# Pairwise kernel interactions of 32 embedded fields, followed by dense layers

A Trainium2 kernel in raw Bass, and a series of changes to it. Each change is traced through the code, then its result is given.

The gpsimd queue gathers embedding rows into the eight-slot ring `gathered`; the tensor engine transposes each chunk of two fields into `tp_ps`, and the scalar engine copies it into `x_sb` and `own_sb`. The first chunk is instead picked by one-hot matmuls. For each of 124 groups the tensor engine multiplies pair kernels from `k_sb` with `x_sb` into the three-slot `t_ps`, the vector engine multiplies by the partner fields into `prod`, and selector matmuls sum over the embedding into `sum_ps`, which the scalar engine keeps as four windows in `pair_sums`. Dense layers then use the weights loaded by the `LATE` transfers. Every crossing between queues is ordered by a semaphore count.

## The inputs

The reference program's inputs, by name, type and shape:

~~~text
dense_ctx: float32 [512, 16]
ids: int32 [512, 32]
tbl_0: float32 [1250, 64]
tbl_1: float32 [1250, 64]
tbl_2: float32 [12500, 64]
tbl_3: float32 [1250, 64]
tbl_4: float32 [12500, 64]
tbl_5: float32 [1250, 64]
tbl_6: float32 [12500, 64]
tbl_7: float32 [1250, 64]
tbl_8: float32 [1000, 64]
tbl_9: float32 [12500, 64]
tbl_10: float32 [125000, 64]
tbl_11: float32 [1250, 64]
tbl_12: float32 [1250, 64]
tbl_13: float32 [12500, 64]
tbl_14: float32 [12500, 64]
tbl_15: float32 [125000, 64]
tbl_16: float32 [1250, 64]
tbl_17: float32 [1000, 64]
tbl_18: float32 [1250, 64]
tbl_19: float32 [125000, 64]
tbl_20: float32 [1250, 64]
tbl_21: float32 [1000, 64]
tbl_22: float32 [1250, 64]
tbl_23: float32 [12500, 64]
tbl_24: float32 [1250, 64]
tbl_25: float32 [1250, 64]
tbl_26: float32 [1250, 64]
tbl_27: float32 [1250, 64]
tbl_28: float32 [1250, 64]
tbl_29: float32 [1250, 64]
tbl_30: float32 [1250, 64]
tbl_31: float32 [1250, 64]
W_top1: float32 [272, 512]
b_top1: float32 [512]
W_top2: float32 [512, 256]
b_top2: float32 [256]
W_top3: float32 [256, 1]
L0_rec_kernel: float32 [64, 496, 64]
L0_rec_W: float32 [256, 496]
L0_rec_b: float32 [256]
~~~

## The kernel

This version passes the check below.

~~~python
from contextlib import ExitStack
import concourse.bass as bass
from concourse import mybir
F32 = mybir.dt.float32
U32 = mybir.dt.uint32
I32 = mybir.dt.int32
ALU = mybir.AluOpType
ACT = mybir.ActivationFunctionType
P = 128
BATCH = 512
FIELDS = 32
EMB = 64
D1 = 256
CTX = 16
H1, H2 = 512, 256
BT = BATCH // P
CHUNKS = FIELDS // 2
SET = 4
FIRST_FIELDS = [8, 17]
FIELD = FIRST_FIELDS + [f for f in range(FIELDS) if f not in FIRST_FIELDS]
V_ROWS = 125
PER = 8
RUN = 4
IOTA = 10
OH_RING = 8
GROUP = []
for c in range(CHUNKS):
    across = [(c, False, [[(i, 2 * c), (i, 2 * c + 1)] for i in (2 * a, 2 * a + 1)]) for a in range(c)]
    within = [(c, True, [[(2 * a + 1, 2 * a), (2 * a + 2, 2 * a + 3)] for a in (c - 3, c - 1)])] if c % SET == SET - 1 else []
    at = (1 - len(GROUP)) % RUN
    GROUP += across[:at] + within + across[at:]
GROUPS = len(GROUP)
NT = 2 * GROUPS
WITHIN = [g for g in range(GROUPS) if GROUP[g][1]]
FIRST_GROUP = [min(g for g in range(GROUPS) if GROUP[g][0] == c) if c else 0 for c in range(CHUNKS)]
BLOCK, BLOCK_OF = [], []
for g, (_, within, tiles) in enumerate(GROUP):
    BLOCK_OF.append(len(BLOCK))
    if within:
        BLOCK.append(((2 * g + 1, (1, ), tiles[1][1][0]), (2 * g, (0, ), tiles[0][0][0])))
        BLOCK.append(((2 * g, (1, ), tiles[0][1][0]), (2 * g + 1, (0, ), tiles[1][0][0])))
    else:
        BLOCK.append(((2 * g, (0, 1), tiles[0][0][0]), (2 * g + 1, (0, 1), tiles[1][0][0])))
BLOCKS = len(BLOCK)
KS = 8
SLICES = BLOCKS // KS
MATRICES = [BLOCK[s * KS + k][half] for s in range(SLICES) for half in range(2) for k in range(KS)]
NM = len(MATRICES)
FIRST_CHUNK = [min(GROUP[g][0] for g in range(GROUPS) if BLOCK_OF[g] >= s * KS) for s in range(SLICES)]
COLS = 4
SLOTS = 16
WINS = -(-NT // (COLS * SLOTS))
REDUCES = NT // COLS
CTX_ROWS = 96
K_EARLY = 4
DMA_ROWS = 112
T_RING = 3
PROD_RING = RUN + 2
G_RING = 8
LEAD = 3
HALF = BATCH // 2
def pair_index(i, j):
    return i * FIELDS - i * (i + 1) // 2 + (j - i - 1)
def reduced_after(g):
    return range(max(0, (g - RUN - 1) // 2), (g - 1) // 2) if g % RUN == 1 else range(0)
def plan():
    steps, chunks = [], 0
    for g in range(GROUPS):
        while chunks < CHUNKS and (chunks < 2 or g >= FIRST_GROUP[chunks] - min(LEAD, (chunks - 1) // 2)):
            steps.append(("fill", chunks))
            chunks += 1
        steps.append(("group", g))
    return steps
def build(nc, ids, ids_t, iota, pick, tables, kern, w_pairs, b_int, ctx_rows, w_ctx_rows, w1, b1, w2, b2, w3, ident, selector, out):
    steps = plan()
    with ExitStack() as ctx:
        def sb(name, shape, dt=F32):
            return ctx.enter_context(nc.sbuf_tensor(name, shape, dt))
        def sem(name):
            return ctx.enter_context(nc.semaphore(name))
        ids_sb = sb("ids_sb", [P, BT, FIELDS], U32)
        ids_bc = sb("ids_bc", [P, 2, BATCH], I32)
        iota_sb = sb("iota_sb", list(iota.shape))
        table_sb = sb("table_sb", [V_ROWS, 2, PER, EMB])
        one_hot = sb("one_hot", [V_ROWS, OH_RING, BATCH])
        gathered = sb("gathered", [P, G_RING, BT, 2 * EMB])
        x_sb = sb("x_sb", [P, CHUNKS, BATCH])
        own_sb = sb("own_sb", [P, SET // 2, BATCH])
        k_sb = sb("k_sb", [P, BLOCKS, P])
        prod = sb("prod", [P, PROD_RING, 2, BATCH])
        pair_sums = sb("pair_sums", [P, WINS, BATCH])
        ident_sb = sb("ident_sb", [P, P])
        sel_sb = sb("sel_sb", [P, 2 * 32 - 2])
        w_pairs_sb = sb("w_pairs_sb", [P, WINS, D1])
        ctx_sb = sb("ctx_sb", [P, BATCH])
        w_ctx_sb = sb("w_ctx_sb", [P, H1])
        w1_sb = sb("w1_sb", [P, D1 // P, H1])
        w2_sb = sb("w2_sb", [P, H1 // P, H2])
        w3_sb = sb("w3_sb", [P, H2 // P])
        w3_wide = sb("w3_wide", [P, H2 // P, 32])
        b_int_sb = sb("b_int_sb", [P, D1 // P])
        b1_sb = sb("b1_sb", [P, H1 // P])
        b2_sb = sb("b2_sb", [P, H2 // P])
        y_sb = sb("y_sb", [P, P])
        z_sb = own_sb[:, 0:2]
        h1_sb = prod[:, 0:2].rearrange("p a b n -> p (a b) n")
        h2_sb = prod[:, 2]
        t_ps = ctx.enter_context(nc.psum_tensor("t_ps", [P, T_RING, 2, BATCH], F32))
        tp_ps = ctx.enter_context(nc.psum_tensor("tp_ps", [P, BATCH], F32))
        sum_ps = ctx.enter_context(nc.psum_tensor("sum_ps", [P, BATCH], F32))
        z_ps = [tp_ps[:], t_ps[:, (GROUPS - 3) % T_RING, 1, :]]
        y_ps = t_ps[:, (GROUPS - 3) % T_RING, 0, 0:P]
        h1_ps = [t_ps[:, g % T_RING, h, :] for g in (GROUPS - 2, GROUPS - 1) for h in range(2)]
        h2_ps = [[bank[:, 0:HALF] for bank in banks] for banks in ((sum_ps, tp_ps), h1_ps[0:2])]
        ids_in = sem("ids_in")
        iota_in = sem("iota_in")
        picks_in = [sem(f"picks_in{f}") for f in range(2)]
        ident_in = sem("ident_in")
        late_in = sem("late_in")
        w3_cleared = sem("w3_cleared")
        w3_ready = sem("w3_ready")
        k_in = [sem(f"k_in{s}") for s in range(SLICES)]
        rows_in = [sem(f"rows_in{r}") for r in range(G_RING)]
        one_hot_ready = sem("one_hot_ready")
        one_hot_used = sem("one_hot_used")
        filled = sem("filled")
        x_ready = sem("x_ready")
        t_ready = sem("t_ready")
        prod_ready = sem("prod_ready")
        prod_used = sem("prod_used")
        window_kept = sem("window_kept")
        z_done = sem("z_done")
        z_kept_a = sem("z_kept_a")
        z_kept_v = sem("z_kept_v")
        h1_done = sem("h1_done")
        h1_kept_a = sem("h1_kept_a")
        h1_kept_v = sem("h1_kept_v")
        h2_done = sem("h2_done")
        h2_kept_a = sem("h2_kept_a")
        h2_kept_v = sem("h2_kept_v")
        y_done = sem("y_done")
        y_kept = sem("y_kept")
        stored = sem("stored")
        block = ctx.enter_context(nc.Block())
        LATE = [(w_pairs_sb[:], w_pairs), (w1_sb[:], w1[0:D1].rearrange("(k p) n -> p k n", p=P)),
                (w2_sb[:], w2.rearrange("(k p) n -> p k n", p=P)), (ctx_sb[0:CTX_ROWS], ctx_rows),
                (ctx_sb[CTX_ROWS:CTX_ROWS + CTX], ctx_rows[0:CTX]), (w_ctx_sb[0:CTX_ROWS], w_ctx_rows),
                (w_ctx_sb[CTX_ROWS:CTX_ROWS + CTX], w_ctx_rows[0:CTX]),
                (w3_sb[:], w3), (b_int_sb[:], b_int), (b1_sb[:], b1), (b2_sb[:], b2)]
        n_late = 16 * len(LATE)
        @block.sync
        def _(sp):
            sp.dma_start(ids_sb[:], ids.bitcast(U32).rearrange("(t p) f -> p t f", p=P)).then_inc(ids_in, 16)
            for f in range(2):
                field = FIRST_FIELDS[f]
                sp.dma_start(ids_bc[:, f, :], ids_t[field:field + 1, :].broadcast_to([P, BATCH])).then_inc(picks_in[f], 16)
            sp.dma_start(ident_sb[:], ident).then_inc(ident_in, 16)
            sp.dma_start(sel_sb[:], selector).then_inc(ident_in, 16)
            for s in range(SLICES):
                if s == 1:
                    sp.wait_ge(one_hot_ready, 2 * PER)
                if s == K_EARLY:
                    sp.wait_ge(filled, 3)
                    for dst, src in LATE:
                        sp.dma_start(dst, src).then_inc(late_in, 16)
                if s >= K_EARLY:
                    sp.wait_ge(filled, max(1, FIRST_CHUNK[s] - 3))
                for half in range(2):
                    n = (2 * s + half) * KS * P
                    sp.dma_start(k_sb[half * EMB:(half + 1) * EMB, KS * s:KS * (s + 1), :].rearrange("p g m -> p (g m)"),
                                 kern[:, n:n + KS * P]).then_inc(k_in[s], 16)
            sp.wait_ge(y_kept, 1)
            sp.dma_start(out.rearrange("(t n) a -> t (n a)", t=BT), y_sb[::32, :]).then_inc(stored, 16)
            sp.wait_ge(stored, 16)
        @block.gpsimd
        def _(pool):
            pool.memset(w3_wide[:], 0.0).then_inc(w3_cleared, 1)
            pool.wait_ge(ids_in, 16)
            for n in range(CHUNKS - 1):
                if n >= G_RING:
                    pool.wait_ge(filled, n - G_RING + 2)
                for f in range(2):
                    field = FIELD[2 * (n + 1) + f]
                    for t in range(BT):
                        pool.indirect_dma_start(
                            gathered[:, n % G_RING, t, f * EMB:(f + 1) * EMB], None, tables[field],
                            bass.IndirectOffsetOnAxis(ap=ids_sb[:, t, field:field + 1], axis=0),
                        ).then_inc(rows_in[n % G_RING], 16)
        @block.tensor
        def _(pe):
            def pick_rows():
                for r in range(PER):
                    for f in range(2):
                        pe.wait_ge(one_hot_ready, 2 * r + f + 1)
                        mm = pe.matmul(tp_ps[f * EMB:(f + 1) * EMB, :], table_sb[:, f, r, :],
                                       one_hot[:, (2 * r + f) % OH_RING, :], start=(r == 0), stop=(r == PER - 1))
                        mm.then_inc(filled if 2 * r + f == 2 * PER - 1 else one_hot_used, 1)
            def turn(c):
                n = c - 1
                if n == 0:
                    pe.wait_ge(ident_in, 32)
                pe.wait_ge(x_ready, 2 * c)
                pe.wait_ge(rows_in[n % G_RING], 2 * BT * 16 * (n // G_RING + 1))
                for t in range(BT):
                    mm = pe.transpose(tp_ps[:, t * P:(t + 1) * P], gathered[:, n % G_RING, t], ident_sb[:])
                mm.then_inc(filled, 1)
            def products(g):
                c, within, tiles = GROUP[g]
                k = BLOCK_OF[g]
                for s in range(SLICES):
                    if k <= s * KS < k + 1 + within:
                        pe.wait_ge(k_in[s], 32)
                if g >= T_RING:
                    pe.wait_ge(prod_ready, g - T_RING + 1)
                if g == FIRST_GROUP[c]:
                    pe.wait_ge(x_ready, 2 * (c + 1))
                t = t_ps[:, g % T_RING]
                low, high = slice(0, EMB), slice(EMB, P)
                if not within:
                    a = tiles[0][0][0] // 2
                    pe.matmul(t[:, 0, :], k_sb[low, k, :], x_sb[low, a, :], start=True, stop=True)
                    pe.matmul(t[:, 1, :], k_sb[high, k, :], x_sb[high, a, :], start=True, stop=True).then_inc(t_ready, 1)
                    return
                a = c - SET + 1
                pe.matmul(t[low, 0, :], k_sb[high, k, low], x_sb[high, a, :], start=True, stop=True)
                pe.matmul(t[high, 1, :], k_sb[low, k, high], x_sb[low, a + 3, :], start=True, stop=True)
                for q in reduced_after(g):
                    reduce(q)
                pe.matmul(t[low, 1, :], k_sb[high, k + 1, low], x_sb[high, a + 2, :], start=True, stop=True)
                pe.matmul(t[high, 0, :], k_sb[low, k + 1, high], x_sb[low, a + 1, :], start=True,
                          stop=True).then_inc(t_ready, 1)
            def reduce(q):
                w, k = q // SLOTS, q % SLOTS
                pe.wait_ge(prod_ready, 2 * q + 2)
                if k == 0 and w >= 1:
                    pe.wait_ge(window_kept, w)
                for j in range(COLS):
                    t = COLS * q + j
                    mm = pe.matmul(sum_ps[32 * j:32 * j + 32, :], sel_sb[:, 30 - 2 * k:62 - 2 * k],
                                   prod[:, (t // 2) % PROD_RING, t % 2, :], start=(k == 0),
                                   stop=(k == SLOTS - 1 or q == REDUCES - 1), tile_position=(0, 32 * j))
                mm.then_inc(prod_used, 1)
            def z_of(m, wins):
                for w in wins:
                    mm = pe.matmul(z_ps[m], w_pairs_sb[:, w, m * P:(m + 1) * P], pair_sums[:, w, :],
                                   start=(w == 0), stop=(w == WINS - 1))
                return mm
            for kind, n in steps:
                if kind == "fill":
                    if n:
                        turn(n)
                    else:
                        pick_rows()
                else:
                    products(n)
                    for q in reduced_after(n) if n not in WITHIN else ():
                        reduce(q)
            pe.wait_ge(late_in, n_late)
            pe.wait_ge(window_kept, WINS - 1)
            z_of(0, range(WINS - 1))
            pe.wait_ge(prod_ready, GROUPS - 2)
            z_of(1, range(WINS - 1))
            for q in range(REDUCES - RUN // 2, REDUCES):
                reduce(q)
            for n in range(H1 // P):
                rows = slice(32 * n, 32 * n + CTX)
                pe.matmul(h1_ps[n], w_ctx_sb[rows, n * P:(n + 1) * P], ctx_sb[rows, :], start=True, stop=False)
            pe.wait_ge(window_kept, WINS)
            for m in range(2):
                z_of(m, [WINS - 1]).then_inc(z_done, 1)
            for m in range(2):
                pe.wait_ge((z_kept_a, z_kept_v)[m], 1)
                for n in range(H1 // P):
                    mm = pe.matmul(h1_ps[n], w1_sb[:, m, n * P:(n + 1) * P], z_sb[:, m, :], start=False, stop=(m == 1))
                    if m == 1:
                        mm.then_inc(h1_done, 1)
            for half in range(2):
                part = slice(half * HALF, (half + 1) * HALF)
                for m in range(H1 // P):
                    if half == 0:
                        pe.wait_ge((h1_kept_a, h1_kept_v)[m % 2], m // 2 + 1)
                    for n in range(H2 // P):
                        mm = pe.matmul(h2_ps[half][n], w2_sb[:, m, n * P:(n + 1) * P], h1_sb[:, m, part],
                                       start=(m == 0), stop=(m == H1 // P - 1))
                        if m == H1 // P - 1:
                            mm.then_inc(h2_done, 1)
            pe.wait_ge(w3_ready, 1)
            for half in range(2):
                pe.wait_ge(h2_kept_a, half + 1)
                pe.wait_ge(h2_kept_v, half + 1)
                for m in range(H2 // P):
                    for t in (2 * half, 2 * half + 1):
                        mm = pe.matmul(y_ps[32 * t:32 * t + 32, :], w3_wide[:, m, :], h2_sb[:, m, t * P:(t + 1) * P],
                                       start=(m == 0), stop=(m == H2 // P - 1), tile_position=(0, 32 * t))
            mm.then_inc(y_done, 1)
        @block.scalar
        def _(act):
            for rows in (slice(0, DMA_ROWS), slice(DMA_ROWS, V_ROWS)):
                act.dma_start(iota_sb[rows], iota[rows]).then_inc(iota_in, 16)
            for f in range(2):
                table = tables[FIRST_FIELDS[f]].rearrange("(p r) e -> p (r e)", r=PER)
                for rows in (slice(0, DMA_ROWS), slice(DMA_ROWS, V_ROWS)):
                    act.dma_start(table_sb[rows, f].rearrange("p r e -> p (r e)"), table[rows]).then_inc(picks_in[f], 16)
            def keep_window(w):
                act.wait_ge(prod_used, min(SLOTS * (w + 1), REDUCES))
                act.copy(pair_sums[:, w, :], sum_ps[:]).then_inc(window_kept, 1)
            for kind, n in steps:
                if kind == "fill":
                    act.wait_ge(filled, n + 1)
                    act.copy(x_sb[:, n, :], tp_ps[:]).then_inc(x_ready, 1)
                    rows = slice(n % 2 * EMB, (n % 2 + 1) * EMB)
                    if n >= SET and n % SET == 0:
                        act.wait_ge(prod_ready, WITHIN[n // SET - 1] + 1)
                    act.copy(own_sb[rows, n % SET // 2, :], tp_ps[rows, :]).then_inc(x_ready, 1)
                else:
                    for q in reduced_after(n):
                        if q % SLOTS == SLOTS - 1:
                            keep_window(q // SLOTS)
            keep_window(WINS - 1)
            act.wait_ge(late_in, n_late)
            act.wait_ge(w3_cleared, 1)
            act.copy(w3_wide[:, :, 0:1], w3_sb[:].rearrange("p (m a) -> p m a", a=1)).then_inc(w3_ready, 1)
            act.wait_ge(z_done, 1)
            act.activation(z_sb[:, 0, :], z_ps[0], ACT.Identity, bias=b_int_sb[:, 0:1]).then_inc(z_kept_a, 1)
            for m in (0, 2):
                act.wait_ge(h1_done, m + 1)
                act.activation(h1_sb[:, m, :], h1_ps[m], ACT.Relu, bias=b1_sb[:, m:m + 1]).then_inc(h1_kept_a, 1)
            for half in range(2):
                part = slice(half * HALF, (half + 1) * HALF)
                act.wait_ge(h2_done, 2 * half + 1)
                act.activation(h2_sb[:, 0, part], h2_ps[half][0], ACT.Relu, bias=b2_sb[:, 0:1]).then_inc(h2_kept_a, 1)
            act.wait_ge(y_done, 1)
            act.copy(y_sb[:], y_ps).then_inc(y_kept, 1)
        @block.vector
        def _(dve):
            dve.wait_ge(iota_in, 32)
            for n in range(2 * PER):
                r, f = n // 2, n % 2
                if r == 0:
                    dve.wait_ge(picks_in[f], 48)
                if n >= OH_RING:
                    dve.wait_ge(one_hot_used, n - OH_RING + 1)
                dve.tensor_scalar(one_hot[:, n % OH_RING, :], ids_bc[0:V_ROWS, f, :], iota_sb[:, IOTA + r:IOTA + r + 1], None,
                                  ALU.is_equal).then_inc(one_hot_ready, 1)
            for g in range(GROUPS):
                c, within, _ = GROUP[g]
                dve.wait_ge(t_ready, g + 1)
                if g >= PROD_RING:
                    dve.wait_ge(prod_used, (g - PROD_RING) // 2 + 1)
                if within:
                    dve.wait_ge(x_ready, 2 * (c + 1))
                    q = own_sb[:]
                else:
                    dve.wait_ge(x_ready, 2 * c + 1)
                    q = x_sb[:, c:c + 1, :].broadcast_to([P, 2, BATCH])
                dve.tensor_tensor(prod[:, g % PROD_RING], t_ps[:, g % T_RING], q, ALU.mult).then_inc(prod_ready, 1)
            dve.wait_ge(late_in, n_late)
            dve.wait_ge(z_done, 2)
            dve.tensor_scalar(z_sb[:, 1, :], z_ps[1], b_int_sb[:, 1:2], None, ALU.add).then_inc(z_kept_v, 1)
            for m in (1, 3):
                dve.wait_ge(h1_done, m + 1)
                dve.tensor_scalar(h1_sb[:, m, :], h1_ps[m], b1_sb[:, m:m + 1], 0.0, ALU.add, ALU.max).then_inc(h1_kept_v, 1)
            for half in range(2):
                part = slice(half * HALF, (half + 1) * HALF)
                dve.wait_ge(h2_done, 2 * half + 2)
                dve.tensor_scalar(h2_sb[:, 1, part], h2_ps[half][1], b2_sb[:, 1:2], 0.0, ALU.add, ALU.max).then_inc(h2_kept_v, 1)
def kernel(**inputs):
    import numpy as np
    import concourse.bacc as bacc
    from concourse.bass_utils import run_bass_kernel_spmd
    kern = np.asarray(inputs["L0_rec_kernel"])
    w = np.asarray(inputs["L0_rec_W"])
    matrices = np.zeros((EMB, NM, 2, EMB), kern.dtype)
    for m, (t, halves, i) in enumerate(MATRICES):
        for h in halves:
            _, j = GROUP[t // 2][2][t % 2][h]
            a, b = FIELD[i], FIELD[j]
            pair = pair_index(min(a, b), max(a, b))
            matrices[:, m, h, :] = kern[:, pair, :].T if a < b else kern[:, pair, :]
    w_pairs = np.zeros((P, WINS, D1), w.dtype)
    for t in range(NT):
        for h in range(2):
            a, b = sorted(FIELD[i] for i in GROUP[t // 2][2][t % 2][h])
            q, k = t // COLS, t // COLS % SLOTS
            w_pairs[32 * (t % COLS) + 2 * k + h, q // SLOTS, :] = w[:, pair_index(a, b)]
    def three_times(rows):
        out = np.zeros((CTX_ROWS, rows.shape[1]), rows.dtype)
        for k in range(3):
            out[32 * k:32 * k + CTX] = rows
        return out
    selector = np.zeros((P, 62), np.float32)
    selector[0:EMB, 30] = 1
    selector[EMB:P, 31] = 1
    row_numbers = [np.arange(V_ROWS)[:, None] * per + np.arange(per) for per in (10, 8)]
    pick = np.zeros((P, 3 * EMB), np.float32)
    pick[np.arange(P), EMB + np.arange(P) % EMB] = 1
    arrays = {
        "ids_t": np.asarray(inputs["ids"]).T,
        "iota": np.concatenate(row_numbers, axis=1).astype(np.float32),
        "pick": pick,
        "ids": np.asarray(inputs["ids"]),
        **{f"tbl_{f}": np.asarray(inputs[f"tbl_{f}"]) for f in range(FIELDS)},
        "kern": matrices.reshape(EMB, NM * P),
        "w_pairs": w_pairs,
        "b_int": np.asarray(inputs["L0_rec_b"]).reshape(-1, P).T,
        "ctx_rows": three_times(np.asarray(inputs["dense_ctx"]).T),
        "w_ctx_rows": three_times(np.asarray(inputs["W_top1"])[D1:]),
        "w1": np.asarray(inputs["W_top1"]),
        "b1": np.asarray(inputs["b_top1"]).reshape(-1, P).T,
        "w2": np.asarray(inputs["W_top2"]),
        "b2": np.asarray(inputs["b_top2"]).reshape(-1, P).T,
        "w3": np.asarray(inputs["W_top3"]).reshape(-1, P).T,
        "ident": np.eye(P, dtype=np.float32),
        "selector": selector,
    }
    nc = bacc.Bacc("TRN2", target_bir_lowering=False, num_devices=1)
    arrays = {f"in_{name}": np.ascontiguousarray(a) for name, a in arrays.items()}
    aps = {name[3:]: nc.dram_tensor(name, a.shape, mybir.dt.from_np(a.dtype), kind="ExternalInput").ap()
           for name, a in arrays.items()}
    tables = [aps.pop(f"tbl_{f}") for f in range(FIELDS)]
    out = nc.dram_tensor("out_y", (BATCH, 1), F32, kind="ExternalOutput").ap()
    build(nc, tables=tables, out=out, **aps)
    return run_bass_kernel_spmd(nc, [arrays], core_ids=[0]).results[0]["out_y"]
~~~

## The check

Each version is built for the chip and then run in the instruction-level simulator with its race detector on. The run must end, and the outputs must be finite and agree with the reference within bounds. A version can fail by a data race (a PSUM bank conflict among them), a semaphore race, a deadlock, NaN or inf, wrong values, a read of memory that it has not written, or a refusal by the build. The simulator fills memory that was never written with NaN and refuses most reads of bytes that still belong to an earlier tile.

## Change 1, to the kernel above

~~~diff
--- before.py
+++ after.py
@@ -157,10 +157,7 @@
             sp.dma_start(ident_sb[:], ident).then_inc(ident_in, 16)
             sp.dma_start(sel_sb[:], selector).then_inc(ident_in, 16)
             for s in range(SLICES):
-                if s == 1:
-                    sp.wait_ge(one_hot_ready, 2 * PER)
                 if s == K_EARLY:
-                    sp.wait_ge(filled, 3)
                     for dst, src in LATE:
                         sp.dma_start(dst, src).then_inc(late_in, 16)
                 if s >= K_EARLY:
~~~

The change removes two waits from the sync queue, the one on `one_hot_ready` before slice 1 of `k_sb` and the one on `filled` before the `LATE` transfers. Two things are to be checked: whether no other access to `k_sb` or the `LATE` destinations needs those transfers held back, and whether every reader of these buffers waits for the full count of `k_in` or `late_in`.

The sync loop fills `k_sb` with 32 transfers, two for each of 16 slices. No two of them share both the 64 partitions and the 8 blocks they write, so no byte of `k_sb` is written twice. The 11 entries of `LATE` also have separate destinations; `ctx_sb` and `w_ctx_sb` are each split at row 96. With one write per byte there are no earlier contents to protect, and an early start of these transfers overwrites nothing.

`products(g)` executes `pe.wait_ge(k_in[s], 32)` for the group whose blocks include `s * KS`. Groups take blocks in rising order, so that wait stands before every matmul on slice `s`, and 32 is the full count of the slice's two transfers. `n_late` is 16 * 11 = 176, the full count of `late_in`; the tensor, scalar and vector queues each wait for it before their first operand from a `LATE` buffer. For `s >= K_EARLY` the wait on `filled` is unchanged, and taking waits out of a queue adds no edge to any cycle. Both places hold.

Verdict: it passes the check.

Result: the version passed the check.

## Change 2, to the kernel above

~~~diff
--- before.py
+++ after.py
@@ -58,6 +58,7 @@
 PROD_RING = RUN + 2
 G_RING = 8
 LEAD = 3
+REST = 192
 HALF = BATCH // 2
 def pair_index(i, j):
     return i * FIELDS - i * (i + 1) // 2 + (j - i - 1)
@@ -98,6 +99,7 @@
         w2_sb = sb("w2_sb", [P, H1 // P, H2])
         w3_sb = sb("w3_sb", [P, H2 // P])
         w3_wide = sb("w3_wide", [P, H2 // P, 32])
+        rest_sb = sb("rest_sb", [P, REST])
         b_int_sb = sb("b_int_sb", [P, D1 // P])
         b1_sb = sb("b1_sb", [P, H1 // P])
         b2_sb = sb("b2_sb", [P, H2 // P])
@@ -123,6 +125,7 @@
         rows_in = [sem(f"rows_in{r}") for r in range(G_RING)]
         one_hot_ready = sem("one_hot_ready")
         one_hot_used = sem("one_hot_used")
+        rested = sem("rested")
         filled = sem("filled")
         x_ready = sem("x_ready")
         t_ready = sem("t_ready")
@@ -182,10 +185,14 @@
                 for f in range(2):
                     field = FIELD[2 * (n + 1) + f]
                     for t in range(BT):
+                        k = (2 * n + f) * BT + t
                         pool.indirect_dma_start(
                             gathered[:, n % G_RING, t, f * EMB:(f + 1) * EMB], None, tables[field],
                             bass.IndirectOffsetOnAxis(ap=ids_sb[:, t, field:field + 1], axis=0),
                         ).then_inc(rows_in[n % G_RING], 16)
+                        if k:
+                            pool.wait_ge(rested, k)
+                        pool.memset(rest_sb[:], 0.0).then_inc(rested, 1)
         @block.tensor
         def _(pe):
             def pick_rows():
~~~

The change adds a buffer `rest_sb` and, after each gather, a memset of it that counts on `rested` and, from the second on, first waits for that semaphore. Two things are to be checked: whether each `rested` wait is reachable and orders its memset after the previous one, and whether the delayed gathers leave the `filled` and `rows_in` waits free of a cycle.

The index `k = (2 * n + f) * BT + t` runs from 0 to 119 in the order in which the gathers are issued. Memset 0 has no wait and adds 1 to `rested`. Memset `k` stands behind `pool.wait_ge(rested, k)`, and exactly the memsets 0 to k - 1 of `rest_sb` precede it, each adding 1 on completion. The count `k` is therefore reachable, and it is reached only when all `k` earlier writes of `rest_sb` have finished. Each overlapping write is ordered after the previous one.

A gather now also stands behind earlier memsets, and those add no wait but the one for memsets before them on the same queue. From n = 8 the queue waits for `filled` at n - 6, which `turn(n - 7)` supplies. That turn needs `rows_in` for chunk n - 8, issued eight chunks earlier, and `x_ready` at 2 * (n - 7), which the scalar queue supplies from chunks already filled. `rested` is awaited on the gpsimd queue alone, so no cycle passes through it. The gathers are delayed but still issued, and every count is met.

Verdict: it passes the check.

Result: the version passed the check.

## Change 3, to the kernel above

~~~diff
--- before.py
+++ after.py
@@ -58,6 +58,7 @@
 PROD_RING = RUN + 2
 G_RING = 8
 LEAD = 3
+FLIGHT = 4
 HALF = BATCH // 2
 def pair_index(i, j):
     return i * FIELDS - i * (i + 1) // 2 + (j - i - 1)
@@ -120,7 +121,7 @@
         w3_cleared = sem("w3_cleared")
         w3_ready = sem("w3_ready")
         k_in = [sem(f"k_in{s}") for s in range(SLICES)]
-        rows_in = [sem(f"rows_in{r}") for r in range(G_RING)]
+        rows_in = [sem(f"rows_in{r}") for r in range(FLIGHT)]
         one_hot_ready = sem("one_hot_ready")
         one_hot_used = sem("one_hot_used")
         filled = sem("filled")
@@ -182,10 +183,13 @@
                 for f in range(2):
                     field = FIELD[2 * (n + 1) + f]
                     for t in range(BT):
+                        k = (2 * n + f) * BT + t
+                        if k >= FLIGHT:
+                            pool.wait_ge(rows_in[k % FLIGHT], 16 * (k // FLIGHT))
                         pool.indirect_dma_start(
                             gathered[:, n % G_RING, t, f * EMB:(f + 1) * EMB], None, tables[field],
                             bass.IndirectOffsetOnAxis(ap=ids_sb[:, t, field:field + 1], axis=0),
-                        ).then_inc(rows_in[n % G_RING], 16)
+                        ).then_inc(rows_in[k % FLIGHT], 16)
         @block.tensor
         def _(pe):
             def pick_rows():
@@ -200,7 +204,8 @@
                 if n == 0:
                     pe.wait_ge(ident_in, 32)
                 pe.wait_ge(x_ready, 2 * c)
-                pe.wait_ge(rows_in[n % G_RING], 2 * BT * 16 * (n // G_RING + 1))
+                for rows in rows_in:
+                    pe.wait_ge(rows, 16 * (n + 1) * 2 * BT // FLIGHT)
                 for t in range(BT):
                     mm = pe.transpose(tp_ps[:, t * P:(t + 1) * P], gathered[:, n % G_RING, t], ident_sb[:])
                 mm.then_inc(filled, 1)
~~~

The change counts gathers on `FLIGHT` semaphores in rotation, makes each gather wait for the previous one on its semaphore, and has `turn` wait on all of them. Two things are to be checked: whether the thresholds in `turn` imply that all gathers of chunk `n` have landed, and whether each gather's wait on `rows_in[k % FLIGHT]` is reachable and leaves one transfer outstanding per semaphore.

Chunk `n` issues gathers k = 8n to 8n + 7, and `k % FLIGHT` sends two of them to each of four semaphores. After chunk `n` a semaphore has been given 2 * (n + 1) gathers, worth 32 * (n + 1). The threshold in `turn`, `16 * (n + 1) * 2 * BT // FLIGHT`, is 32 * (n + 1), and `turn` asks it of all four. The last turn, n = 14, needs 480, which is the total of 30 gathers per semaphore.

Gather `k` is preceded on its semaphore by `k // FLIGHT` gathers, and it waits for `16 * (k // FLIGHT)`, their full sum. Those were issued earlier on the same queue, so the count arrives. The Trainium skill's DMA page warns that two transfers in flight on one semaphore can fill each other's count; here the next gather starts only when the previous one has landed whole, so one is outstanding per semaphore. A later chunk therefore cannot supply part of 32 * (n + 1). The `filled` wait at n - 6 still guards slot reuse from n = 8, and `turn(n - 7)` behind it needs no gather after chunk n - 8, so no circle closes.

Verdict: it passes the check.

Result: the version passed the check.
